# A change to a kernel

A Trainium2 kernel in Tile for eight cores. Each change is traced through the code before it is run; then its result is given, and at the end why.

## The inputs

From the reference program:

~~~python
kernel_name = 'mk_adj_ffn_d2_adj_r2_6b20e5'
~~~

The reference program's inputs, by name, type and shape, before any split over the cores:

~~~text
x: bfloat16 [16, 512, 256]
adj: bfloat16 [16, 512, 512]
L0_gnn_W1: bfloat16 [256, 256]
L0_gnn_b1: bfloat16 [256]
L0_gnn_W2: bfloat16 [256, 256]
L0_gnn_b2: bfloat16 [256]
L0_gnn_W3: bfloat16 [256, 256]
L0_gnn_b3: bfloat16 [256]
L0_ffn_Wr: bfloat16 [8, 256]
L0_ffn_br: bfloat16 [8]
L0_ffn_W1: bfloat16 [8, 256, 512]
L0_ffn_b1: bfloat16 [8, 512]
L0_ffn_W2: bfloat16 [8, 512, 256]
L0_ffn_b2: bfloat16 [8, 256]
L1_gnn_Wp: bfloat16 [8, 256, 32]
L1_gnn_bp: bfloat16 [8, 32]
L1_gnn_C: bfloat16 [8, 32, 32]
L1_ffn_gate_w: bfloat16 [64, 256]
L1_ffn_w1: bfloat16 [64, 256, 128]
L1_ffn_w3: bfloat16 [64, 256, 128]
L1_ffn_w2: bfloat16 [64, 128, 256]
L1_ffn_sw1: bfloat16 [256, 256]
L1_ffn_sw3: bfloat16 [256, 256]
L1_ffn_sw2: bfloat16 [256, 256]
~~~

## The kernel

This version passes the check below. Parts that the changes do not touch are left out, as marked.

~~~python
from collections import defaultdict
from contextlib import ExitStack
from itertools import chain
import concourse.bass as bass
import concourse.tile as tile
from concourse import mybir
from concourse.kernels.custom_comms.mesh import tile_mesh_allgather_device
F32 = mybir.dt.float32
BF16 = mybir.dt.bfloat16
I32 = mybir.dt.int32
ALU = mybir.AluOpType
ACT = mybir.ActivationFunctionType
AX = mybir.AxisListType
GROUPS = [list(range(8))]
MAGIC = 12582912.0
NBLK = 80
NSLOT = 64 * NBLK
UNITS = (4, 2)
DUMP = 100000.0
LAG = 6.0
def input_shard_spec():
    return {}
def kernel(tc, ins, outs):
# ... lines 24 to 26 left out
    with es:
        W = es.enter_context(tc.tile_pool(name="W", bufs=1))
        sb = es.enter_context(tc.tile_pool(name="sb", bufs=2))
        ps = es.enter_context(tc.tile_pool(name="ps", bufs=3, space=bass.MemoryType.PSUM))
        pS = es.enter_context(tc.tile_pool(name="pS", bufs=2, space=bass.MemoryType.PSUM))
        dr = es.enter_context(tc.tile_pool(name="dr", bufs=1, space=bass.MemoryType.DRAM))
        def psf(shape, name):
            return ps.tile(shape, F32, name=name, tag="g")
        def psb(shape, name):
            return ps.tile(shape, BF16, name=name, tag="g")
        xin, adjr = [], []
        for g in range(2):
            xi = W.tile([128, 4, 256], BF16, name=f"xin{g}")
            xin.append(xi)
        for g in range(2):
            ar = sb.tile([128, 8, 2, 256], BF16, name="every", bufs=2)
            adjr.append(ar[:, 0:4].rearrange("p a b c -> p a (b c)"))
        def load_x(g):
            nc.sync.dma_start(
                out=xin[g][:],
                in_=ins["x"][bass.ds(pid + 8 * g, 1), :, :].rearrange("o (t p) d -> p (o t) d", p=128),
            )
        def load_adj(g):
            nc.sync.dma_start(
                out=adjr[g],
                in_=ins["adj"][bass.ds(pid + 8 * g, 1), :, :].rearrange("o (t p) d -> p (o t) d", p=128),
            )
        load_x(0)
        load_adj(0)
        gW1 = W.tile([128, 2, 256], BF16, name="gW1")
        gW2 = W.tile([128, 2, 256], BF16, name="gW2")
        gW3 = W.tile([128, 2, 256], BF16, name="gW3")
        rows = W.tile([1, 520], BF16, name="rows")
        brow = W.tile([38, 128], BF16, name="brow")
        b2e = W.tile([8, 256], BF16, name="b2e")
        rin = W.tile([72, 256], BF16, name="rin")
        Wp = W.tile([128, 2, 256], BF16, name="Wp")
        Craw = W.tile([128, 2, 32], BF16, name="Craw")
        s13 = W.tile([128, 2, 2, 256], BF16, name="s13")
        s2 = W.tile([128, 2, 256], BF16, name="s2")
# ... lines 67 to 90 left out
        wcat = dr.tile([64, 3, 128, 256], BF16, name="wcat")
        pieces = [(4 * q, w) for q in range(16) for w in range(3)]
        def copy_weights(n):
            for _ in range(n):
                q, w = pieces.pop(0)
                src = ins["L1_ffn_" + ("w1", "w3", "w2")[w]][q : q + 4].rearrange("e a b -> e (a b)")
                last_c[:] = [nc.sync.dma_start(out=wcat[q : q + 4, w].rearrange("e p f -> e (p f)"), in_=src)]
        last_c = []
        copy_weights(13)
        identf = W.tile([128, 128], F32, name="identf")
# ... lines 101 to 105 left out
        ident = W.tile([128, 128], BF16, name="ident")
        nc.vector.tensor_copy(out=ident[:], in_=identf[:])
        ones = W.tile([128, 128], BF16, name="ones")
        nc.vector.memset(ones[:], 1.0)
        onesf = W.tile([128, 128], F32, name="onesf")
        nc.gpsimd.memset(onesf[:], 1.0)
        tri = W.tile([128, 128], BF16, name="tri")
# ... lines 113 to 116 left out
        hmask = W.tile([128, 4, 32], BF16, name="hmask")
# ... lines 118 to 125 left out
        iotp = W.tile([NBLK, 1], F32, name="iotp")
        nc.gpsimd.iota(iotp[:], pattern=[[0, 1]], base=0, channel_multiplier=1,
                       allow_small_or_imprecise_dtypes=True)
        rtri = W.tile([128, 8, 8], F32, name="rtri")
        nc.gpsimd.affine_select(
            out=rtri[:], in_=onesf[:, 0:64].rearrange("p (a b) -> p a b", a=8), compare_op=ALU.is_gt, fill=0.0,
            base=0, pattern=[[1, 8], [-1, 8]], channel_multiplier=0,
        )
        before = W.tile([128, 8], F32, name="before")
        nc.gpsimd.dma_start(out=before[:], in_=rtri[:, bass.ds(pid, 1), :].rearrange("p o r -> p (o r)"))
        iot8 = W.tile([128, 8], F32, name="iot8")
        nc.gpsimd.iota(iot8[:], pattern=[[1, 8]], base=0, channel_multiplier=0, allow_small_or_imprecise_dtypes=True)
        iotd = W.tile([128, 8], F32, name="iotd")
        nc.gpsimd.iota(iotd[:], pattern=[[128, 8]], base=0, channel_multiplier=1,
                       allow_small_or_imprecise_dtypes=True)
        nhalf = W.tile([128, 8], F32, name="nhalf")
        nc.gpsimd.memset(nhalf[:], -0.5)
        ebase = W.tile([128, 8], F32, name="ebase")
        nc.gpsimd.memset(ebase[:], 2.718281828459045)
        zero = W.tile([128, 512], BF16, name="zero")
        nc.vector.memset(zero[:], 0.0)
        scratch = [dr.tile([512 * UNITS[g] + 1024, 256], BF16, name=f"scr{g}") for g in range(2)]
        ybuf = [dr.tile([512 * UNITS[g], 256], BF16, name=f"yb{g}") for g in range(2)]
        scrf = dr.tile([NSLOT + 1024, 256], BF16, name="scrf")
        ybf = dr.tile([NSLOT, 256], BF16, name="ybf")
        def zero_fill(eng, buf, n):
            for i in range(0, n, 2560):
                m = min(2560, n - i)
                eng.dma_start(
                    out=buf[i : i + m, :].rearrange("(a p b) d -> p a (b d)", p=128, b=2),
                    in_=zero[:].unsqueeze(1).broadcast_to([128, m // 256, 512]),
                )
        pb = psb([128, 38], "pb")
        nc.tensor.transpose(pb[:], brow[:], ident[0:38, 0:38])
        bcol = W.tile([128, 38], F32, name="bcol")
        nc.vector.tensor_copy(out=bcol[:], in_=pb[:])
        b1col = W.tile([128, 8, 4], F32, name="b1col")
        nc.vector.tensor_copy(out=b1col[:], in_=pb[:, 4:36].rearrange("p (e k) -> p e k", e=8))
        pr = psb([128, 2, 72], "pr")
        for k in range(2):
            nc.tensor.transpose(pr[:, k, :], rin[:, k::2], ident[0:72, 0:72])
        rT = W.tile([128, 2, 72], BF16, name="rT")
        nc.vector.tensor_copy(out=rT[:], in_=pr[:])
        Cbd0 = W.tile([128, 2, 4, 32], BF16, name="Cbd0")
        for a in range(2):
            nc.vector.tensor_tensor(
                out=Cbd0[:, a], in0=hmask[:], in1=Craw[:, a, :].unsqueeze(1).broadcast_to([128, 4, 32]), op=ALU.mult
            )
        pc = psb([128, 2, 128], "pc")
        for a in range(2):
            nc.tensor.transpose(pc[:, a, :], Cbd0[:, a].rearrange("p a b -> p (a b)"), ident[:])
        Cbd = W.tile([128, 2, 128], BF16, name="Cbd")
        nc.vector.tensor_copy(out=Cbd[:], in_=pc[:])
        everyc = [W.tile([128, 8, 64], F32, name=f"everyc{g}") for g in range(2)]
        last_pow = []
        left = W.tile([128, 64], F32, name="left")
        def layernorm(x, g, pool=False):
            st = sb.tile([128, 4, 6], F32, name="lnst", tag="lnst")
            mv = sb.tile([128, 4, 2], F32, name="lnmv", tag="lnmv")
# ... lines 185 to 187 left out
            ve = sb.tile([128, 4], F32, name="lnve", tag="lnve")
            nc.vector.tensor_scalar(out=ve[:], in0=mv[:, :, 1], scalar1=1e-5, scalar2=None, op0=ALU.add)
            rs = sb.tile([128, 4], F32, name="lnrs", tag="lnrs")
            if pool:
                last_pow.append(nc.gpsimd.tensor_tensor(out=rs[:], in0=ve[:], in1=nhalf[:, 0:4], op=ALU.pow))
            else:
                nc.vector.tensor_scalar(
                    out=rs[:].bitcast(I32), in0=ve[:].bitcast(I32), scalar1=-0.5, scalar2=1597463007.0,
                    op0=ALU.mult, op1=ALU.add,
                )
                nc.vector.tensor_scalar(out=ve[:], in0=ve[:], scalar1=-0.5, scalar2=None, op0=ALU.mult)
                for _ in range(2):
                    sq = sb.tile([128, 4], F32, name="lnsq")
                    nc.vector.tensor_tensor(out=sq[:], in0=rs[:], in1=rs[:], op=ALU.mult)
                    nc.vector.tensor_tensor(out=sq[:], in0=sq[:], in1=ve[:], op=ALU.mult)
                    nc.vector.scalar_tensor_tensor(
                        out=rs[:], in0=sq[:], scalar=1.5, in1=rs[:], op0=ALU.add, op1=ALU.mult
                    )
            xn = sb.tile([128, 4, 256], BF16, name="xn", tag=f"xn{g}", bufs=1)
            for t in range(4):
                nc.vector.tensor_scalar(
                    out=xn[:, t], in0=x[:, t], scalar1=mv[:, t, 0:1], scalar2=rs[:, t : t + 1],
                    op0=ALU.subtract, op1=ALU.mult,
                )
            return xn
        def transp(xn, g, bufs=1):
            xT = sb.tile([128, 2, 512], BF16, name="xT", tag=f"xT{g}", bufs=bufs)
            pt = psb([128, 2, 512], "pt")
            for t in range(4):
                for k in range(2):
                    nc.tensor.transpose(pt[:, k, 128 * t : 128 * t + 128], xn[:, t, k::2], ident[:])
            nc.vector.tensor_copy(out=xT[:], in_=pt[:])
            return xT
        def graph(g):
            xT = transp(layernorm(xin[g], g, True), g)
            yield
            adjT = sb.tile([128, 4, 512], BF16, name="adjT", tag=f"adjT{g}", bufs=1)
            for h in range(2):
                pa = psb([128, 2, 512], "pa")
                for m in range(2):
                    for t in range(4):
                        mt = 2 * h + m
                        nc.tensor.transpose(
                            pa[:, m, 128 * t : 128 * t + 128], adjr[g][:, t, 128 * mt : 128 * mt + 128], ident[:]
                        )
                nc.scalar.copy(out=adjT[:, 2 * h : 2 * h + 2], in_=pa[:])
                yield
            x1 = sb.tile([128, 4, 256], F32, name="x1", tag=f"x1{g}", bufs=1)
            for li, (w, bi) in enumerate(((gW1, 0), (gW2, 2), (gW3, None))):
                sup = sb.tile([128, 4, 256], BF16, name="sup", tag=f"sup{g}", bufs=1)
# ... lines 238 to 247 left out
                if li < 2:
                    xT = sb.tile([128, 2, 512], BF16, name="xT", tag=f"xT{g}", bufs=1)
# ... lines 250 to 290 left out
            lg = sb.tile([128, 4, 8], F32, name="lg", tag=f"lg{g}", bufs=1)
            nc.vector.tensor_copy(out=lg[:], in_=pl[:])
            yield
            mx = sb.tile([128, 4, 8], F32, name="mx", tag=f"mx{g}", bufs=1)
            for t in range(4):
                nc.vector.max(out=mx[:, t], in_=lg[:, t])
            comb = sb.tile([128, 4, 8], F32, name="comb", tag=f"comb{g}", bufs=1)
            sel = sb.tile([128, 4, 8], BF16, name="sel")
# ... lines 299 to 306 left out
            act = sb.tile([128, 8], F32, name="act")
            nc.vector.tensor_reduce(out=act[:], in_=pn[:].rearrange("p t e -> p e t"), axis=AX.X, op=ALU.add)
            nc.vector.tensor_scalar(out=act[:], in0=act[:], scalar1=0.0, scalar2=None, op0=ALU.is_gt)
            cum = sb.tile([128, 8], F32, name="cum")
# ... lines 311 to 313 left out
            nact = sb.tile([1, 1], I32, name="nact", tag=f"nact{g}", bufs=1)
            nc.vector.tensor_copy(out=nact[:], in_=cum[0:1, 7:8])
            nc.vector.tensor_tensor(out=cum[:], in0=cum[:], in1=act[:], op=ALU.subtract)
            sel8 = sb.tile([128, 8, 8], F32, name="sel8", tag=f"sel8{g}", bufs=1)
# ... lines 318 to 324 left out
            eid = sb.tile([1, 8, 8], F32, name="eid")
# ... lines 326 to 328 left out
            eidf = sb.tile([1, 8], F32, name="eidf")
            nc.vector.tensor_reduce(out=eidf[:], in_=eid[:], axis=AX.X, op=ALU.add)
            eidi = sb.tile([1, 8], I32, name="eidi", tag=f"eidi{g}", bufs=1)
            nc.vector.tensor_copy(out=eidi[:], in_=eidf[:])
            yield
            df = sb.tile([128, 4, 8], F32, name="df")
# ... lines 335 to 337 left out
            th = sb.tile([128, 4, 8], F32, name="th")
            nc.scalar.activation(out=th[:], in_=df[:], func=ACT.Tanh, scale=0.5)
            dn = sb.tile([128, 4, 8], F32, name="dn")
            nc.vector.tensor_scalar(out=dn[:], in0=th[:], scalar1=1.0, scalar2=None, op0=ALU.add)
            nc.vector.reciprocal(out=dn[:], in_=dn[:])
            ex = sb.tile([128, 4, 8], F32, name="ex")
            nc.vector.tensor_scalar(out=ex[:], in0=dn[:], scalar1=2.0, scalar2=-1.0, op0=ALU.mult, op1=ALU.add)
            sm = sb.tile([128, 4], F32, name="sm")
# ... lines 346 to 352 left out
            combj = sb.tile([128, 8, 4], F32, name="combj", tag=f"combj{g}", bufs=1)
            prod = sb.tile([128, 8, 4, 8], F32, name="prod", bufs=1)
# ... lines 355 to 365 left out
            combT = sb.tile([8, 512], BF16, name="combT", tag=f"combT{g}", bufs=1)
# ... lines 367 to 378 left out
            def experts(js):
# ... lines 380 to 382 left out
                for j, er in zip(js, ers):
                    rare = js[0] > 0
                    ew = sb.tile([128, 2, 1024], BF16, name="ew", tag="ewr" if rare else "ew", bufs=1 if rare else 4)
                    eb = sb.tile([128, 4], F32, name="eb", tag="ebr" if rare else "eb", bufs=1 if rare else 4)
# ... lines 387 to 401 left out
                for j in js:
                    ew, eb = wl[j]
                    hT = [
                        sb.tile([128, 512], BF16, name="hT", tag="hTr" if rare else "hT", bufs=4 if rare else 6)
# ... lines 406 to 446 left out
            XpT = sb.tile([128, 2, 512], BF16, name="XpT", bufs=1)
            XcT = sb.tile([128, 2, 512], BF16, name="XcT", bufs=1)
            XpR = sb.tile([128, 4, 256], BF16, name="XpR", bufs=1)
            def project(a):
                pp = psf([128, 512], "ppT" + "ab"[g])
                for k in range(2):
# ... lines 453 to 463 left out
            for h in range(2):
                pp = psf([128, 2, 256], "ppR" + "ab"[g])
                for t in range(2):
                    n = 2 * h + t
                    for k in range(2):
                        nc.tensor.matmul(
                            pp[:, t], xT[:, k, 128 * n : 128 * n + 128], Wp[:, k], start=(k == 0), stop=False
                        )
                    nc.tensor.matmul(pp[:, t], ones[0:1, :], rows[:, 256:512], start=False, stop=True)
                nc.scalar.copy(out=XpR[:, 2 * h : 2 * h + 2], in_=pp[:])
                yield
            yield from project(1)
            x3 = x2
            for a in range(2):
                pav = ps.tile([128, 4, 128], F32, name="pav", bufs=1)
                nc.tensor.matmul(
                    pav[:].rearrange("p a b -> p (a b)"), zero[0:1, 0:128], zero[0:1, :], start=True, stop=False
                )
                for mt in range(4):
                    for hp in range(2):
                        pS_ = pS.tile([128, 2, 512], F32, name="pS")
                        for hh in range(2):
                            h4 = 2 * hp + hh
                            r = slice(32 * h4, 32 * h4 + 32)
                            nc.tensor.matmul(
                                pS_[:, hh], XpT[r, a, 128 * mt : 128 * mt + 128], XcT[r, a], start=True, stop=True,
                                tile_position=(32 * h4, 0),
                            )
                        sm_ = sb.tile([128, 2, 512], BF16, name="sm_")
                        nc.vector.tensor_tensor(
                            out=sm_[:], in0=pS_[:], in1=adjT[:, mt].unsqueeze(1).broadcast_to([128, 2, 512]),
                            op=ALU.mult,
                        )
                        at = sb.tile([128, 2, 512], BF16, name="at")
# ... lines 498 to 511 left out
            yield 'gnn'
            xn = layernorm(x3, g)
            xT = transp(xn, g)
            yield
            pl = psf([128, 4, 64], "pl2" + "ab"[g])
# ... lines 517 to 521 left out
            lg = sb.tile([128, 4, 64], F32, name="lg2", bufs=1)
            nc.vector.tensor_copy(out=lg[:], in_=pl[:])
            yield
            mx = sb.tile([128, 4, 8], F32, name="mx2", tag=f"mx2{g}", bufs=1)
            for t in range(4):
                nc.vector.max(out=mx[:, t], in_=lg[:, t])
            oh = sb.tile([128, 2, 4, 64], BF16, name="oh", tag=f"oh{g}", bufs=1)
            for k in range(2):
                nc.vector.tensor_tensor(
                    out=oh[:, k], in0=lg[:], in1=mx[:, :, k : k + 1].broadcast_to([128, 4, 64]), op=ALU.is_equal
                )
            ohs = sb.tile([128, 4, 64], BF16, name="ohs", tag=f"ohs{g}", bufs=1)
# ... lines 534 to 536 left out
            for t in range(4):
                nc.tensor.matmul(pp[:, t], tri[:], ohs[:, t], start=True, stop=(t == 0))
                for u in range(t):
                    nc.tensor.matmul(pp[:, t], ones[:], ohs[:, u], start=False, stop=(u == t - 1))
            for t in range(4):
                nc.tensor.matmul(pp[:, 4], ones[:], ohs[:, t], start=(t == 0), stop=(t == 3))
            pos = sb.tile([128, 5, 64], F32, name="pos", tag=f"pos{g}", bufs=1)
# ... lines 544 to 546 left out
            tile_mesh_allgather_device(
                tc, everyc[g][:], tot, "R p f -> S p R f", replica_groups=GROUPS, stream="counts"
            )
            yield "m1"
            gsum = sb.tile([128, 8, 64], F32, name="gsum", bufs=1)
            gs = nc.vector.tensor_tensor(
                out=gsum[:], in0=everyc[g][:], in1=before[:].unsqueeze(2).broadcast_to([128, 8, 64]), op=ALU.mult
            )
            behind("hr", gs)
            goff = sb.tile([128, 64], F32, name="goff", bufs=1)
            nc.vector.tensor_reduce(out=goff[:], in_=gsum[:].rearrange("p r e -> p e r"), axis=AX.X, op=ALU.add)
            nval = sb.tile([128, 64], F32, name="nval", tag=f"nval{g}", bufs=1)
            if g == 0:
                nc.vector.tensor_scalar(
                    out=nval[:], in0=goff[:], scalar1=-1.0, scalar2=512.0, op0=ALU.mult, op1=ALU.add
                )
            else:
                nc.vector.tensor_tensor(out=nval[:], in0=left[:], in1=goff[:], op=ALU.subtract)
            nc.vector.scalar_tensor_tensor(
                out=nval[:], in0=nval[:], scalar=0.0, in1=tot, op0=ALU.max, op1=ALU.min
            )
            nbk = sb.tile([128, 64], F32, name="nbk", tag=f"nbk{g}", bufs=1)
# ... lines 569 to 572 left out
            bend = sb.tile([128, 64], F32, name="bend", tag=f"bend{g}", bufs=1)
# ... lines 574 to 576 left out
            cmp = sb.tile([NBLK, 64], F32, name="cmp", bufs=1)
            nc.vector.tensor_scalar(out=cmp[:], in0=bend[0:NBLK, :], scalar1=iotp[:], scalar2=None, op0=ALU.is_le)
            ebk = sb.tile([NBLK, 1], F32, name="ebk")
# ... lines 580 to 584 left out
            ebi = sb.tile([1, NBLK], I32, name="ebi", tag=f"ebi{g}", bufs=1)
            nc.vector.tensor_scalar(out=ebi[:], in0=pe[:], scalar1=63.0, scalar2=None, op0=ALU.min)
            yield
            base = sb.tile([128, 64], F32, name="base")
            nc.vector.tensor_tensor(out=base[:], in0=bend[:], in1=nbk[:], op=ALU.subtract)
            nc.vector.tensor_scalar(out=base[:], in0=base[:], scalar1=64.0, scalar2=None, op0=ALU.mult)
            sl = sb.tile([128, 4, 64], F32, name="sl", bufs=1)
# ... lines 592 to 600 left out
            slk = sb.tile([128, 8], F32, name="slk", tag=f"slk{g}", bufs=1)
            tmp = sb.tile([128, 2, 4, 64], F32, name="tmp", bufs=1)
# ... lines 603 to 609 left out
            def scatter(buf, lim):
                far = sb.tile([128, 8], F32, name="far")
                nc.vector.tensor_scalar(out=far[:], in0=iotd[:], scalar1=float(lim), scalar2=None, op0=ALU.add)
                inn = sb.tile([128, 8], F32, name="inn")
                nc.vector.tensor_scalar(out=inn[:], in0=slk[:], scalar1=float(lim), scalar2=None, op0=ALU.is_lt)
                dst = sb.tile([128, 8], F32, name="dst")
                nc.vector.tensor_tensor(out=dst[:], in0=slk[:], in1=far[:], op=ALU.subtract)
                nc.vector.tensor_tensor(out=dst[:], in0=dst[:], in1=inn[:], op=ALU.mult)
                sli = sb.tile([128, 8], I32, name="sli", tag=f"sli{g}", bufs=1)
                nc.vector.tensor_tensor(out=sli[:], in0=dst[:], in1=far[:], op=ALU.add)
                prev_sc = []
                for k in range(2):
                    for t in range(4):
                        sc = nc.gpsimd.indirect_dma_start(
                            out=buf[:, :],
                            out_offset=bass.IndirectOffsetOnAxis(ap=sli[:, 4 * k + t : 4 * k + t + 1], axis=0),
                            in_=xn[:, t],
                            in_offset=None,
                        )
                        for p in prev_sc:
                            tc.declare_no_dep(sc.ins, p, reason="scatters write distinct slots")
                        prev_sc.append(sc.ins)
                slm = sb.tile([128, 8], I32, name="slm", tag=f"slm{g}", bufs=1)
                nc.vector.tensor_scalar(out=slm[:], in0=slk[:], scalar1=float(lim - 1), scalar2=None, op0=ALU.min)
                return slm
            lim = 512 * UNITS[g]
            slm = scatter(scratch[g], lim)
            if g == 0:
                nc.vector.tensor_reduce(
                    out=left[:], in_=everyc[0][:].rearrange("p r e -> p e r"), axis=AX.X, op=ALU.add
                )
                nc.vector.tensor_scalar(
# ... lines 642 to 644 left out
            def load_w(u):
                wov = sb.tile([128, 8, 768], BF16, name="wov", bufs=3)
                for q in range(2):
                    b = 8 * u + 4 * q
                    _, ers = nc.values_load_multi_w_load_instructions(
                        ebi[0:1, b : b + 4], engines=[mybir.EngineType.SP], min_val=0, max_val=63
                    )
                    for j in range(4):
                        last_w.append(
                            nc.sync.dma_start(
                                out=wov[:, 4 * q + j, :].rearrange("p (w f) -> p w f", w=3),
                                in_=wcat[bass.ds(ers[j], 1)].rearrange("o w p f -> p (o w) f"),
                            )
                        )
                return wov
            def load_x(u, src):
                xs = sb.tile([128, 4, 256], BF16, name="xs", bufs=3)
                nc.sync.dma_start(
                    out=xs[:], in_=src[512 * u : 512 * u + 512, :].rearrange("(b p) d -> p b d", p=128)
                )
                return xs
            def hidden(wov, sT):
                p13 = pS.tile([128, 2, 512], F32, name="pS")
                for j in range(8):
                    for w in range(2):
                        for k in range(2):
                            nc.tensor.matmul(
                                p13[:, w, 64 * j : 64 * j + 64],
                                wov[:, j, 256 * w + 128 * k : 256 * w + 128 * k + 128],
                                sT[:, k, 64 * j : 64 * j + 64],
                                start=(k == 0), stop=(k == 1),
                            )
                hr = sb.tile([128, 512], BF16, name="hr")
                marks["hr"].append(swiglu(p13[:, 0], p13[:, 1], hr[:]))
                return hr
            def outrows(u, wov, hr, dst):
                yr = sb.tile([128, 4, 256], BF16, name="yr", bufs=2)
                for h in range(2):
                    py = psf([128, 2, 256], "pyr" + "ab"[g])
                    for t in range(2):
                        for q in range(2):
                            j = 4 * h + 2 * t + q
                            yo = nc.tensor.matmul(
                                py[64 * q : 64 * q + 64, t], hr[:, 64 * j : 64 * j + 64], wov[:, j, 512:768],
                                start=True, stop=True, tile_position=(0, 64 * q),
                            )
                    nc.scalar.copy(out=yr[:, 2 * h : 2 * h + 2], in_=py[:])
                marks["yo"].append(yo)
                nc.sync.dma_start(
                    out=dst[512 * u : 512 * u + 512, :].rearrange("(b p) d -> p b d", p=128), in_=yr[:]
                )
            def load(m, n, src):
                both = [(load_w(u), load_x(u, src)) for u in range(min(m, n))]
                return [w for w, _ in both], [x for _, x in both]
            def units(n, src, dst, ahead):
                ws, xs = ahead
                m = len(ws)
                hr = [None] * n
                for u in range(n + 1):
                    if u < n:
                        sT = transp(xs[u], "s", 2)
                        yield
                        hr[u] = hidden(ws[u], sT)
                        yield
                    if u > 0:
                        outrows(u - 1, ws[u - 1], hr[u - 1], dst)
                        if u - 1 + m < n:
                            ws.append(load_w(u - 1 + m))
                            xs.append(load_x(u - 1 + m, src))
                        yield
            ahead = load(3, UNITS[g], scratch[g])
            yield "ml"
            if g == 0:
                rout = units(UNITS[g], scratch[g], ybuf[g], ahead)
                for _ in range(2):
                    next(rout)
                    yield
                yield "u0"
            hs = sb.tile([128, 2, 512], BF16, name="hs", bufs=1)
# ... lines 724 to 733 left out
            for h in range(2):
                py = psf([128, 2, 256], "pys" + "ab"[g])
                for t in range(2):
# ... lines 737 to 741 left out
                    nc.vector.scalar_tensor_tensor(
                        out=x3[:, n], in0=py[:, t], scalar=0.5, in1=x3[:, n], op0=ALU.mult, op1=ALU.add
                    )
                    yield
            ev = sb.tile([128, 4, 2], F32, name="ev", tag=f"ev{g}", bufs=1)
            nc.vector.tensor_scalar(out=ev[:], in0=mx[:, :, 0:2], scalar1=-1.0, scalar2=None, op0=ALU.mult)
            nc.gpsimd.tensor_tensor(
                out=ev[:].rearrange("p a b -> p (a b)"), in0=ebase[:], in1=ev[:].rearrange("p a b -> p (a b)"),
                op=ALU.pow,
            )
            nc.vector.tensor_scalar(out=ev[:], in0=ev[:], scalar1=1.0, scalar2=None, op0=ALU.add)
            nc.vector.reciprocal(out=ev[:], in_=ev[:])
            ssum = sb.tile([128, 4], F32, name="ssum", tag=f"ssum{g}", bufs=1)
            nc.vector.tensor_reduce(out=ssum[:], in_=ev[:], axis=AX.X, op=ALU.add)
            nc.vector.tensor_scalar(out=ssum[:], in0=ssum[:], scalar1=1e-20, scalar2=None, op0=ALU.add)
            nc.vector.reciprocal(out=ssum[:], in_=ssum[:])
            nc.vector.tensor_scalar(out=ssum[:], in0=ssum[:], scalar1=1.25, scalar2=None, op0=ALU.mult)
            wk = sb.tile([128, 2, 4], F32, name="wk", tag=f"wk{g}", bufs=1)
            nc.vector.tensor_scalar(
                out=wk[:].rearrange("p a b -> p (a b)"), in0=slk[:], scalar1=DUMP / 2, scalar2=None, op0=ALU.is_lt
            )
            nc.vector.tensor_tensor(
                out=wk[:], in0=wk[:], in1=ssum[:].unsqueeze(1).broadcast_to([128, 2, 4]), op=ALU.mult
            )
            nc.vector.tensor_tensor(
                out=wk[:], in0=wk[:], in1=ev[:].rearrange("p t k -> p k t"), op=ALU.mult
            )
            yield "m3"
            if g == 1:
                rout = units(UNITS[g], scratch[g], ybuf[g], ahead)
            yield from rout
            yield "m4"
            yield
            def combine(idx, src, pin=False):
                yg = sb.tile([128, 8, 256], BF16, name="yg", bufs=1)
                ot = sb.tile([128, 4, 256], BF16, name="ot", bufs=1)
                for t in range(4):
                    for k in range(2):
                        gi = nc.gpsimd.indirect_dma_start(
                            out=yg[:, 4 * k + t],
                            out_offset=None,
                            in_=src[:, :],
                            in_offset=bass.IndirectOffsetOnAxis(ap=idx[:, 4 * k + t : 4 * k + t + 1], axis=0),
                        )
                        if pin and t == 0 and k == 0:
                            tc.keep_in_program_order(gi)
                    cs = sb.tile([128, 256], F32, name="cs", bufs=1)
                    nc.vector.scalar_tensor_tensor(
                        out=cs[:], in0=yg[:, t], scalar=wk[:, 0, t : t + 1], in1=x3[:, t], op0=ALU.mult, op1=ALU.add
                    )
                    nc.vector.scalar_tensor_tensor(
                        out=ot[:, t], in0=yg[:, 4 + t], scalar=wk[:, 1, t : t + 1], in1=cs[:],
                        op0=ALU.mult, op1=ALU.add,
                    )
                es = [(g, h, sb.tile([128, 8, 2, 256], BF16, name="every", bufs=2)) for h in range(2)]
                flat = [every[:].rearrange("p r t d -> p r (t d)") for _, _, every in es]
                with tc.collective(replica_groups=GROUPS, shared_outs=flat, sems=2, stream="rows") as cc:
                    incs = [
                        cc.remote_dma_broadcast_einops(
                            flat[h], ot[:, 2 * h : 2 * h + 2].rearrange("p t d -> p (t d)"),
                            remote_sem=cc.sems[h], repeat="R p f -> S p R f",
                        )
                        for h in range(2)
                    ]
                    for h in range(2):
                        cc.wait_inc(cc.sems[h], incs[h], acquire=[flat[h]])
                return es
            def rest():
                zero_fill(nc.sync, scrf, NSLOT)
                idx = scatter(scrf, NSLOT)
                for _ in units(NBLK // 8, scrf, ybf, load(2, NBLK // 8, scrf)):
                    pass
                for e in combine(idx, ybf):
                    store(*e)
            res[g] = (combine(slm, ybuf[g], g == 1), rest)
            yield "m5"
        def store(g, h, every, pin=False):
            for t in range(2):
                last_w[:] = [nc.sync.dma_start(
                    out=outs[0][8 * g : 8 * g + 8, 256 * h + 128 * t : 256 * h + 128 * t + 128, :].rearrange(
                        "r p d -> p r d"
                    ),
                    in_=every[:, :, t],
                )]
                if pin:
                    tc.keep_in_program_order(last_w[-1])
        def swiglu(p1, p3, out):
            th = sb.tile([128, 512], F32, name="swt")
            nc.scalar.activation(out=th[:], in_=p1, func=ACT.Tanh, scale=0.5)
            nc.vector.scalar_tensor_tensor(
                out=th[:], in0=th[:], scalar=1.0, in1=p1, op0=ALU.add, op1=ALU.mult
            )
            return nc.vector.tensor_tensor(out=out, in0=th[:], in1=p3, op=ALU.mult)
# ... lines 835 to 837 left out
        def behind(mark, ins):
            if marks[mark]:
                tc.add_manual_dep(
                    ins.ins, marks[mark][-1].ins.name,
                    mybir.DependencyInfo(mybir.DependencyClass.NoSync, mybir.DependencyReason.DATA),
                    reason="after the units so far",
                )
        res = {}
        gens = [graph(0), graph(1)]
        def run(q, upto):
            for lab in gens[q]:
                if lab == upto:
                    return
                yield
        def merge(a, b, ca, cb, lag=0.0):
            now, live = [0.0, lag], [a, b]
            while live:
                k = min(range(len(live)), key=lambda v: now[v])
                if next(live[k], "end") == "end":
                    del live[k], now[k]
                else:
                    now[k] += (ca if live[k] is a else cb)
        def alone(a):
            for _ in a:
                pass
# ... lines 863 to 877 left out
        for _ in range(4):
# ... lines 879 to 885 left out
        nbs = sb.tile([1, 2, 8], F32, name="nbs", bufs=1)
        run = sb.tile([1, 64], F32, name="run", bufs=1)
        nc.gpsimd.memset(run[:], 512.0)
        for g in range(2):
            nb2 = sb.tile([1, 8, 64], F32, name="nb2", tag="gsum", bufs=1)
# ... lines 891 to 901 left out
        nbm = sb.tile([1, 1], F32, name="nbm", bufs=1)
        nc.vector.tensor_reduce(out=nbm[:], in_=nbs[:].rearrange("p g r -> p (g r)"), axis=AX.X, op=ALU.max)
        nbi = sb.tile([1, 1], I32, name="nbi", bufs=1)
# ... lines 905 to 914 left out
~~~

## The check

Each version is built for the chip and then run in the instruction-level simulator with its race detector on. The run must end, and the outputs must be finite and agree with the reference within bounds. A version can fail by a data race, a semaphore race, a deadlock, NaN or inf, wrong values, a read of memory that it has not written, or a refusal by the build. The simulator fills memory that was never written with NaN and refuses most reads of bytes that still belong to an earlier tile. Tile gives a tile its slot at its first write; tiles of one tag take their slots in the order in which the code first writes them, while other ready work may be reordered; a deadlock over slots is found when the kernel is built.

## Change 1, to the kernel above

~~~diff
--- before.py
+++ after.py
@@ -17,6 +17,7 @@
 NSLOT = 64 * NBLK
 UNITS = (4, 2)
 DUMP = 100000.0
+ROW = 258
 LAG = 6.0
 def input_shard_spec():
     return {}
@@ -142,18 +143,22 @@
         nc.gpsimd.memset(nhalf[:], -0.5)
         ebase = W.tile([128, 8], F32, name="ebase")
         nc.gpsimd.memset(ebase[:], 2.718281828459045)
-        zero = W.tile([128, 512], BF16, name="zero")
+        zero = W.tile([128, 2 * ROW], BF16, name="zero")
         nc.vector.memset(zero[:], 0.0)
-        scratch = [dr.tile([512 * UNITS[g] + 1024, 256], BF16, name=f"scr{g}") for g in range(2)]
-        ybuf = [dr.tile([512 * UNITS[g], 256], BF16, name=f"yb{g}") for g in range(2)]
-        scrf = dr.tile([NSLOT + 1024, 256], BF16, name="scrf")
-        ybf = dr.tile([NSLOT, 256], BF16, name="ybf")
+        scratch = [dr.tile([512 * UNITS[g] + 1024, ROW], BF16, name=f"scr{g}") for g in range(2)]
+        scrf = dr.tile([NSLOT + 1024, ROW], BF16, name="scrf")
+        iott = W.tile([128, 512], BF16, name="iott")
+        nc.gpsimd.iota(iott[:], pattern=[[1, 512]], base=-256, channel_multiplier=0,
+                       allow_small_or_imprecise_dtypes=True)
+        iotc = W.tile([128, 4], F32, name="iotc")
+        nc.gpsimd.iota(iotc[:], pattern=[[128, 4]], base=-256, channel_multiplier=1,
+                       allow_small_or_imprecise_dtypes=True)
         def zero_fill(eng, buf, n):
             for i in range(0, n, 2560):
                 m = min(2560, n - i)
                 eng.dma_start(
                     out=buf[i : i + m, :].rearrange("(a p b) d -> p a (b d)", p=128, b=2),
-                    in_=zero[:].unsqueeze(1).broadcast_to([128, m // 256, 512]),
+                    in_=zero[:].unsqueeze(1).broadcast_to([128, m // 256, 2 * ROW]),
                 )
         pb = psb([128, 38], "pb")
         nc.tensor.transpose(pb[:], brow[:], ident[0:38, 0:38])
@@ -203,10 +208,10 @@
                     nc.vector.scalar_tensor_tensor(
                         out=rs[:], in0=sq[:], scalar=1.5, in1=rs[:], op0=ALU.add, op1=ALU.mult
                     )
-            xn = sb.tile([128, 4, 256], BF16, name="xn", tag=f"xn{g}", bufs=1)
+            xn = sb.tile([128, 4, ROW], BF16, name="xn", tag=f"xn{g}", bufs=1)
             for t in range(4):
                 nc.vector.tensor_scalar(
-                    out=xn[:, t], in0=x[:, t], scalar1=mv[:, t, 0:1], scalar2=rs[:, t : t + 1],
+                    out=xn[:, t, 0:256], in0=x[:, t], scalar1=mv[:, t, 0:1], scalar2=rs[:, t : t + 1],
                     op0=ALU.subtract, op1=ALU.mult,
                 )
             return xn
@@ -215,7 +220,7 @@
             pt = psb([128, 2, 512], "pt")
             for t in range(4):
                 for k in range(2):
-                    nc.tensor.transpose(pt[:, k, 128 * t : 128 * t + 128], xn[:, t, k::2], ident[:])
+                    nc.tensor.transpose(pt[:, k, 128 * t : 128 * t + 128], xn[:, t, k:256:2], ident[:])
             nc.vector.tensor_copy(out=xT[:], in_=pt[:])
             return xT
         def graph(g):
@@ -477,7 +482,7 @@
             for a in range(2):
                 pav = ps.tile([128, 4, 128], F32, name="pav", bufs=1)
                 nc.tensor.matmul(
-                    pav[:].rearrange("p a b -> p (a b)"), zero[0:1, 0:128], zero[0:1, :], start=True, stop=False
+                    pav[:].rearrange("p a b -> p (a b)"), zero[0:1, 0:128], zero[0:1, 0:512], start=True, stop=False
                 )
                 for mt in range(4):
                     for hp in range(2):
@@ -525,6 +530,12 @@
             mx = sb.tile([128, 4, 8], F32, name="mx2", tag=f"mx2{g}", bufs=1)
             for t in range(4):
                 nc.vector.max(out=mx[:, t], in_=lg[:, t])
+            ev = sb.tile([128, 4, 2], F32, name="ev", tag=f"ev{g}", bufs=1)
+            nc.vector.tensor_scalar(out=ev[:], in0=mx[:, :, 0:2], scalar1=-1.0, scalar2=None, op0=ALU.mult)
+            nc.gpsimd.tensor_tensor(
+                out=ev[:].rearrange("p a b -> p (a b)"), in0=ebase[:], in1=ev[:].rearrange("p a b -> p (a b)"),
+                op=ALU.pow,
+            )
             oh = sb.tile([128, 2, 4, 64], BF16, name="oh", tag=f"oh{g}", bufs=1)
             for k in range(2):
                 nc.vector.tensor_tensor(
@@ -547,6 +558,19 @@
             tile_mesh_allgather_device(
                 tc, everyc[g][:], tot, "R p f -> S p R f", replica_groups=GROUPS, stream="counts"
             )
+            nc.vector.tensor_scalar(out=ev[:], in0=ev[:], scalar1=1.0, scalar2=None, op0=ALU.add)
+            nc.vector.reciprocal(out=ev[:], in_=ev[:])
+            ssum = sb.tile([128, 4], F32, name="ssum", tag=f"ssum{g}", bufs=1)
+            nc.vector.tensor_reduce(out=ssum[:], in_=ev[:], axis=AX.X, op=ALU.add)
+            nc.vector.tensor_scalar(out=ssum[:], in0=ssum[:], scalar1=1e-20, scalar2=None, op0=ALU.add)
+            nc.vector.reciprocal(out=ssum[:], in_=ssum[:])
+            xe = [xn, sb.tile([128, 4, ROW], BF16, name="xe", tag=f"xe{g}", bufs=1)]
+            nc.scalar.dma_start(out=xe[1][:, :, 0:256], in_=xn[:, :, 0:256])
+            for k in range(2):
+                nc.vector.tensor_copy(out=xe[k][:, :, 256], in_=iotc[:])
+                nc.vector.scalar_tensor_tensor(
+                    out=xe[k][:, :, 257], in0=ssum[:], scalar=1.25, in1=ev[:, :, k], op0=ALU.mult, op1=ALU.mult
+                )
             yield "m1"
             gsum = sb.tile([128, 8, 64], F32, name="gsum", bufs=1)
             gs = nc.vector.tensor_tensor(
@@ -623,17 +647,14 @@
                         sc = nc.gpsimd.indirect_dma_start(
                             out=buf[:, :],
                             out_offset=bass.IndirectOffsetOnAxis(ap=sli[:, 4 * k + t : 4 * k + t + 1], axis=0),
-                            in_=xn[:, t],
+                            in_=xe[k][:, t],
                             in_offset=None,
                         )
                         for p in prev_sc:
                             tc.declare_no_dep(sc.ins, p, reason="scatters write distinct slots")
                         prev_sc.append(sc.ins)
-                slm = sb.tile([128, 8], I32, name="slm", tag=f"slm{g}", bufs=1)
-                nc.vector.tensor_scalar(out=slm[:], in0=slk[:], scalar1=float(lim - 1), scalar2=None, op0=ALU.min)
-                return slm
             lim = 512 * UNITS[g]
-            slm = scatter(scratch[g], lim)
+            scatter(scratch[g], lim)
             if g == 0:
                 nc.vector.tensor_reduce(
                     out=left[:], in_=everyc[0][:].rearrange("p r e -> p e r"), axis=AX.X, op=ALU.add
@@ -658,7 +679,7 @@
                         )
                 return wov
             def load_x(u, src):
-                xs = sb.tile([128, 4, 256], BF16, name="xs", bufs=3)
+                xs = sb.tile([128, 4, ROW], BF16, name="xs", bufs=3)
                 nc.sync.dma_start(
                     out=xs[:], in_=src[512 * u : 512 * u + 512, :].rearrange("(b p) d -> p b d", p=128)
                 )
@@ -677,7 +698,15 @@
                 hr = sb.tile([128, 512], BF16, name="hr")
                 marks["hr"].append(swiglu(p13[:, 0], p13[:, 1], hr[:]))
                 return hr
-            def outrows(u, wov, hr, dst):
+            def outrows(u, wov, xs, hr, acc):
+                meta = sb.tile([128, 4, 2], F32, name="meta")
+                nc.vector.tensor_copy(out=meta[:], in_=xs[:, :, 256:258])
+                sel = sb.tile([128, 4, 512], BF16, name="selw", tag="ew", bufs=4)
+                for b in range(4):
+                    nc.vector.tensor_scalar(
+                        out=sel[:, b], in0=iott[:], scalar1=meta[:, b, 0:1], scalar2=meta[:, b, 1:2],
+                        op0=ALU.is_equal, op1=ALU.mult,
+                    )
                 yr = sb.tile([128, 4, 256], BF16, name="yr", bufs=2)
                 for h in range(2):
                     py = psf([128, 2, 256], "pyr" + "ab"[g])
@@ -690,16 +719,27 @@
                             )
                     nc.scalar.copy(out=yr[:, 2 * h : 2 * h + 2], in_=py[:])
                 marks["yo"].append(yo)
-                nc.sync.dma_start(
-                    out=dst[512 * u : 512 * u + 512, :].rearrange("(b p) d -> p b d", p=128), in_=yr[:]
-                )
+                if u % 2 == 0:
+                    for h in range(2):
+                        nc.tensor.matmul(
+                            acc[:, 2 * h : 2 * h + 2].rearrange("p a b -> p (a b)"), zero[0:1, 0:128],
+                            zero[0:1, 0:512], start=True, stop=False,
+                        )
+                for h in range(2):
+                    for b in range(4):
+                        for n in (2 * h, 2 * h + 1):
+                            nc.tensor.matmul(
+                                acc[:, n], sel[:, b, 128 * n : 128 * n + 128], yr[:, b],
+                                start=False, stop=(u % 2 == 1 and b == 3 and n % 2 == 1),
+                            )
             def load(m, n, src):
                 both = [(load_w(u), load_x(u, src)) for u in range(min(m, n))]
                 return [w for w, _ in both], [x for _, x in both]
-            def units(n, src, dst, ahead):
+            def units(n, src, ahead, out):
                 ws, xs = ahead
                 m = len(ws)
                 hr = [None] * n
+                part = x3
                 for u in range(n + 1):
                     if u < n:
                         sT = transp(xs[u], "s", 2)
@@ -707,15 +747,30 @@
                         hr[u] = hidden(ws[u], sT)
                         yield
                     if u > 0:
-                        outrows(u - 1, ws[u - 1], hr[u - 1], dst)
-                        if u - 1 + m < n:
-                            ws.append(load_w(u - 1 + m))
-                            xs.append(load_x(u - 1 + m, src))
+                        v = u - 1
+                        if v % 2 == 0:
+                            acc = pS.tile([128, 4, 256], F32, name="pS")
+                        outrows(v, ws[v], xs[v], hr[v], acc)
+                        if v % 2 == 1:
+                            if v == n - 1:
+                                to = out
+                            elif v == 1:
+                                to = sb.tile([128, 4, 256], F32, name="part", bufs=1)
+                            else:
+                                to = part
+                            for h in range(2):
+                                r = slice(2 * h, 2 * h + 2)
+                                nc.vector.tensor_tensor(out=to[:, r], in0=acc[:, r], in1=part[:, r], op=ALU.add)
+                            part = to
+                        if v + m < n:
+                            ws.append(load_w(v + m))
+                            xs.append(load_x(v + m, src))
                         yield
             ahead = load(3, UNITS[g], scratch[g])
             yield "ml"
+            ot = sb.tile([128, 4, 256], BF16, name="ot", bufs=2)
+            rout = units(UNITS[g], scratch[g], ahead, ot)
             if g == 0:
-                rout = units(UNITS[g], scratch[g], ybuf[g], ahead)
                 for _ in range(2):
                     next(rout)
                     yield
@@ -743,56 +798,10 @@
                         out=x3[:, n], in0=py[:, t], scalar=0.5, in1=x3[:, n], op0=ALU.mult, op1=ALU.add
                     )
                     yield
-            ev = sb.tile([128, 4, 2], F32, name="ev", tag=f"ev{g}", bufs=1)
-            nc.vector.tensor_scalar(out=ev[:], in0=mx[:, :, 0:2], scalar1=-1.0, scalar2=None, op0=ALU.mult)
-            nc.gpsimd.tensor_tensor(
-                out=ev[:].rearrange("p a b -> p (a b)"), in0=ebase[:], in1=ev[:].rearrange("p a b -> p (a b)"),
-                op=ALU.pow,
-            )
-            nc.vector.tensor_scalar(out=ev[:], in0=ev[:], scalar1=1.0, scalar2=None, op0=ALU.add)
-            nc.vector.reciprocal(out=ev[:], in_=ev[:])
-            ssum = sb.tile([128, 4], F32, name="ssum", tag=f"ssum{g}", bufs=1)
-            nc.vector.tensor_reduce(out=ssum[:], in_=ev[:], axis=AX.X, op=ALU.add)
-            nc.vector.tensor_scalar(out=ssum[:], in0=ssum[:], scalar1=1e-20, scalar2=None, op0=ALU.add)
-            nc.vector.reciprocal(out=ssum[:], in_=ssum[:])
-            nc.vector.tensor_scalar(out=ssum[:], in0=ssum[:], scalar1=1.25, scalar2=None, op0=ALU.mult)
-            wk = sb.tile([128, 2, 4], F32, name="wk", tag=f"wk{g}", bufs=1)
-            nc.vector.tensor_scalar(
-                out=wk[:].rearrange("p a b -> p (a b)"), in0=slk[:], scalar1=DUMP / 2, scalar2=None, op0=ALU.is_lt
-            )
-            nc.vector.tensor_tensor(
-                out=wk[:], in0=wk[:], in1=ssum[:].unsqueeze(1).broadcast_to([128, 2, 4]), op=ALU.mult
-            )
-            nc.vector.tensor_tensor(
-                out=wk[:], in0=wk[:], in1=ev[:].rearrange("p t k -> p k t"), op=ALU.mult
-            )
             yield "m3"
-            if g == 1:
-                rout = units(UNITS[g], scratch[g], ybuf[g], ahead)
             yield from rout
             yield "m4"
-            yield
-            def combine(idx, src, pin=False):
-                yg = sb.tile([128, 8, 256], BF16, name="yg", bufs=1)
-                ot = sb.tile([128, 4, 256], BF16, name="ot", bufs=1)
-                for t in range(4):
-                    for k in range(2):
-                        gi = nc.gpsimd.indirect_dma_start(
-                            out=yg[:, 4 * k + t],
-                            out_offset=None,
-                            in_=src[:, :],
-                            in_offset=bass.IndirectOffsetOnAxis(ap=idx[:, 4 * k + t : 4 * k + t + 1], axis=0),
-                        )
-                        if pin and t == 0 and k == 0:
-                            tc.keep_in_program_order(gi)
-                    cs = sb.tile([128, 256], F32, name="cs", bufs=1)
-                    nc.vector.scalar_tensor_tensor(
-                        out=cs[:], in0=yg[:, t], scalar=wk[:, 0, t : t + 1], in1=x3[:, t], op0=ALU.mult, op1=ALU.add
-                    )
-                    nc.vector.scalar_tensor_tensor(
-                        out=ot[:, t], in0=yg[:, 4 + t], scalar=wk[:, 1, t : t + 1], in1=cs[:],
-                        op0=ALU.mult, op1=ALU.add,
-                    )
+            def combine(ot):
                 es = [(g, h, sb.tile([128, 8, 2, 256], BF16, name="every", bufs=2)) for h in range(2)]
                 flat = [every[:].rearrange("p r t d -> p r (t d)") for _, _, every in es]
                 with tc.collective(replica_groups=GROUPS, shared_outs=flat, sems=2, stream="rows") as cc:
@@ -808,12 +817,13 @@
                 return es
             def rest():
                 zero_fill(nc.sync, scrf, NSLOT)
-                idx = scatter(scrf, NSLOT)
-                for _ in units(NBLK // 8, scrf, ybf, load(2, NBLK // 8, scrf)):
+                scatter(scrf, NSLOT)
+                of = sb.tile([128, 4, 256], BF16, name="ot", bufs=2)
+                for _ in units(NBLK // 8, scrf, load(2, NBLK // 8, scrf), of):
                     pass
-                for e in combine(idx, ybf):
+                for e in combine(of):
                     store(*e)
-            res[g] = (combine(slm, ybuf[g], g == 1), rest)
+            res[g] = (combine(ot), rest)
             yield "m5"
         def store(g, h, every, pin=False):
             for t in range(2):
~~~

### Trace

1. Hunks in order.
- `ROW = 258`: a row now holds 256 features, a token number and a weight.
- `zero` grows to 516 columns, `scratch`/`scrf` to 258; `ybuf`/`ybf` go; `iott` (bf16) and `iotc` (fp32) come.
- `layernorm`: `xn` is `[128,4,258]`, filled in columns 0:256. `transp` reads `k:256:2`.
- The pav opener reads `zero[0:1, 0:512]`.
- `ev` and `ssum` move ahead of "m1"; `xe` (tag `xe{g}`) and an SBUF-to-SBUF DMA are new.
- `scatter` sends `xe[k][:, t]`; `slm` goes.
- `xs` widens. `outrows` gets `meta`, `selw` (tag "ew") and matmuls into `acc`.
- `units` opens `acc` (tag "pS") for two units at a time and adds into `part` or `out`.
- `ot` moves with bufs=2; gathers, `wk`, `cs`, `yg` and a pin go. `rest` follows suit.

2. Are token numbers exact in bf16? `iotc` gives 128t+p-256, from -256 (t=0,p=0) to 255 (t=3,p=127). `iott` runs 0-256 to 511-256 over the free dimension. An 8-bit significand represents every integer of magnitude up to 256. `is_equal` in fp32 therefore matches exactly one column of 512. The offset of -256 closes this.

3. Who writes the scattered 516 bytes? For k=0, `xe[0]` is `xn`: columns 0:256 come from `layernorm`, 256 from `tensor_copy`, 257 from `scalar_tensor_tensor`. For k=1 columns 0:256 come from `nc.scalar.dma_start(...)`, the others from the same loop at k=1. All precede `scatter` in the code, so Tile draws the dependencies. An ACT-queue DMA is HWDGE and a plain copy, no cast and no transpose, as the Trainium skill's DMA page allows. DVE writes to `xn` columns 256:258 touch no byte the copy reads.

4. Do rows not reached by a token hurt? The row is zero through `zero_fill`, whose two sides are now both `[128, m//256, 516]`: for 2048 rows, a=8. The call that fills `scratch[g]` is left out. A zero row has number 0 and weight 0, so it hits column 256 with `1*0`, and its `yr` is finite. Dropped tokens go to rows `lim + 128k + p`, past the 512*UNITS rows that `load_x` reads; this replaces the `DUMP / 2` mask in `wk`.

5. Do weights agree with before? Before: 1/(sum+1e-20), times 1.25, times `ev[k]`. After: `(ssum*1.25)*ev[:, :, k]`, rounded to bf16 once. The relative error is below 0.4% on the routed part, and outputs are bf16 anyway. `mx` is complete before `ev`; the pow is the same Pool instruction. No value fault follows.

6. Does the selection matmul contract the right rows? `xs[p,b]` is slot 128b+p. `yr[:, 2h+t]` at partitions 64q comes from j=4h+2t+q, slots 64j = 128(2h+t)+64q. So `yr[p,b]` is slot 128b+p too. lhsT `sel[:, b, 128n:128n+128]` is K=128, M=128; rhs is `[128,256]`; output `acc[:, n]` is token 128n+m, as in `x3[:, n]`. Both operands are bf16 in SBUF. The layout closes.

7. PSUM bits. `acc` is 4 KiB, two banks; `acc[:, 2h:2h+2]` is one bank of 512 fp32. On even u, `zero[0:1,0:128]` x `zero[0:1,0:512]` with start=True clears and sets the whole bank; all later ones have start=False and add. The Trainium skill's PSUM page says `first_mm` clears a whole bank, and no other start lands in these banks until release. n=2h lacks a stop of its own, but n=2h+1 issues the last stop in that bank, and that page says `last_mm` has no effect on hardware. The DVE add for h=0 may run while PE still writes h=1: different banks.

8. Units by hand, g=0, n=4, m=3. u=0: hidden(0). u=1: hidden(1), acc A opened, outrows(0), load 3. u=2: hidden(2), outrows(1), `part` = A + x3. u=3: hidden(3), acc B, outrows(2). u=4: outrows(3), v=3=n-1, `ot` = B + part. g=1, n=2: v=1=n-1 first, so `ot` = acc + x3. rest, n=10: v=1 makes `part`, 3, 5, 7 add in place, 9 writes `of`. Each branch is reached in range, and n is always even.
Does `part = x3` at generator start catch a stale x3? It is the same tile, and g=0's two `next(rout)` stop after hidden(0); the add is emitted after "m3".

9. Can pS deadlock? Bufs=2, and `acc` keeps one slot across hidden(u+1), which takes the other: first-write order p13(0), p13(1), A, p13(2). p13(0) and p13(1) are freed by swiglu; A takes a freed slot, and p13(2) the other. Attention tiles of the other graph need one slot at a time. A stall would need two open `acc` tiles with a further hidden behind them: g=0's A and g=1's acc. g=1 opens its only after its "m3", and the driver lines that order "m3" and "m4" are left out. `behind` and "u0" hint that g=0's units go first, but this stays open as a risk.

10. Tag "ew": `selw` is 4*512*2 = 4096 bytes, equal to `ew`. Slots come free when experts' matmuls, or outrows' own, end; expert work does not wait on `sel`. `experts` is partly left out. No cycle shows.
`xs` is now held until outrows(v) reads `meta`, but `wov`, also bufs=3 and paired with it, was already held that long, and `load_x(v+m)` is emitted after. No new wait cycle.

11. Operand rules: `meta` is fp32 `[P,1]` twice with one dtype; the add has one PSUM input; Pool touches only SBUF. Slice `1:256:2` has 128 elements. These are legal.

12. Removals: nothing printed still names `ybuf`, `ybf`, `slm` or `wk`; left-out lines cannot be checked. The pin on g=1's first gather goes with the gather; data dependencies and the collective's `acquire` remain. The plain `yield` after "m4" carried no label, so `run` still meets "m5".

13. Space: growth is `xe` 2*2064, `part` 4096, `ot` 2048, `iott` 1024, some small; `yg` 4096 and `cs` 1024 go. Net about 6 KiB per partition; the total cannot be formed.

14. Weighing: no printed line gives a fault. The riskiest new access is `acc` across two units in pool pS, closed within one graph by the order in step 8 and the freed p13 slots. Residual risks are a slot deadlock from overlapping graphs and SBUF space. The forecast is a pass.

Verdict before the run: it passes the check (chance of passing: 72 in 100).

### Result

The version passed the check.

## Why change 1 passed

A near version produced NaN or inf:

~~~text
concourse.bass_interp.WorkerFailure: Worker process crashed during simulation: 1 (exit code 1), 2 (exit code 1), 3 (exit code 1), 4 (exit code 1), 5 (exit code 1), 6 (exit code 1), 7 (exit code 1), 8 (exit code 1)
Worker 1 raised bass_rust.NonfiniteError: xn_2058 has 1 nan elements, 0.0030048076923076925%
(The other workers' errors are in this exception's `raised`, and on stderr.)
~~~

From that version to this one:

~~~diff
--- before.py
+++ after.py
@@ -18,5 +18,5 @@
 UNITS = (4, 2)
 DUMP = 100000.0
-ROW = 260
+ROW = 258
 LAG = 6.0
 def input_shard_spec():
@@ -568,8 +568,7 @@
             nc.scalar.dma_start(out=xe[1][:, :, 0:256], in_=xn[:, :, 0:256])
             for k in range(2):
-                meta = xe[k][:].bitcast(F32)
-                nc.vector.tensor_copy(out=meta[:, :, 128], in_=iotc[:])
+                nc.vector.tensor_copy(out=xe[k][:, :, 256], in_=iotc[:])
                 nc.vector.scalar_tensor_tensor(
-                    out=meta[:, :, 129], in0=ssum[:], scalar=1.25, in1=ev[:, :, k], op0=ALU.mult, op1=ALU.mult
+                    out=xe[k][:, :, 257], in0=ssum[:], scalar=1.25, in1=ev[:, :, k], op0=ALU.mult, op1=ALU.mult
                 )
             yield "m1"
@@ -701,9 +700,10 @@
                 return hr
             def outrows(u, wov, xs, hr, acc):
-                meta = xs[:].bitcast(F32)
+                meta = sb.tile([128, 4, 2], F32, name="meta")
+                nc.vector.tensor_copy(out=meta[:], in_=xs[:, :, 256:258])
                 sel = sb.tile([128, 4, 512], BF16, name="selw", tag="ew", bufs=4)
                 for b in range(4):
                     nc.vector.tensor_scalar(
-                        out=sel[:, b], in0=iott[:], scalar1=meta[:, b, 128:129], scalar2=meta[:, b, 129:130],
+                        out=sel[:, b], in0=iott[:], scalar1=meta[:, b, 0:1], scalar2=meta[:, b, 1:2],
                         op0=ALU.is_equal, op1=ALU.mult,
                     )
~~~

A scattered row now carries a token number and a weight behind its 256 features, and the easiest break was how those two are stored. Here `out=xe[k][:, :, 256]` and `out=xe[k][:, :, 257]` write them as bf16 values. -256 to 255 is exact in bf16, and `iott` holds the same numbers, so `is_equal` still finds one column. `meta` widens both to fp32 in `outrows`.

The near version had `ROW = 260` and wrote fp32 through `xe[k][:].bitcast(F32)`, so each value filled two bf16 columns of a tile later read as bf16. The message reports one NaN in `xn_2058`, 0.0030048%, which is 1 in 33280 = 128*260: the size of one `xn[:, t]`, likely the scatter's source `xe[0][:, t]`. The token numbers as fp32 have zero low halves and finite high halves. A weight's low half is arbitrary mantissa, and 256 of 65536 patterns have an all-ones exponent, so one hit among 128 rows is unsurprising.

The message does not state the rule, but its count of 33280 bf16 elements shows what happened in this read: the simulator judged the elements of `xn` as bf16, as they were read, and the only printed read of all 260 columns of `xn[:, t]` is the scatter, a copy. The scatter is a same-dtype copy, so on a chip the bytes should survive; not run.

The trace in hindsight. The forecast was right. Steps 2, 3 and 5 decided it: exact bf16 token numbers, every scattered byte written beforehand, and one bf16 rounding of the weight. They cover this version's risk, though the trace never asked whether the payload columns are finite when read as bf16.

Step 4 is false in "rows `lim + 128k + p`": `iotd` has eight columns indexed `4 * k + t`, so the row is lim + 128(4k+t) + p. The remaining numbers recount correctly.

Step 9 left slot order between the graphs open, resting on left-out driver lines, and step 13 left the space total open. The pass settles both for the build. Step 4's fill of `scratch[g]` and step 12's search for remaining names also rested on left-out lines.

To carry over. When a change packs fp32 values into a bf16 tile by bitcast, check each later read under the bf16 dtype, copies included: the low half of an fp32 value can read as NaN to the simulator. If the values tolerate bf16, store them as bf16 and widen after the load.
